# Interleave attention matmuls with the Q and V projections, and give the feed-forward down projection a second pair of PSUM banks

A Trainium2 kernel in raw Bass, reviewed for correctness before it was run.

## The reference

~~~python
import numpy as np
import jax
import jax.numpy as jnp
def _softmax(x, axis=-1):
    return jax.nn.softmax(x, axis=axis)
def _gelu(x):
    return jax.nn.gelu(x, approximate=True)
def _silu(x):
    return jax.nn.silu(x)
def _sigmoid(x):
    return jax.nn.sigmoid(x)
def _layernorm(x, axis=-1, eps=1e-05):
    m = jnp.mean(x, axis=axis, keepdims=True)
    v = jnp.var(x, axis=axis, keepdims=True)
    return (x - m) / jnp.sqrt(v + eps)
def _scatter_add(tgt, idx, src, axis=0):
    return tgt.at[idx].add(src)
def _segment_sum(src, seg, n):
    return jax.ops.segment_sum(src, seg, n)
kernel_name = 'mk_seq_preln_d1_jaxref_r4_31269d'
def setup_inputs(seed: int=0):
    np.random.seed(seed)
    _w = jnp.asarray
    def _L0_attn_setup():
        import jax, jax.numpy as jnp
        import numpy as np
        HIDDEN = 1024
        NUM_HEADS = 32
        HEAD_DIM = HIDDEN // NUM_HEADS
        def _fp8_roundtrip(x):
            return x.astype(jnp.float8_e4m3fn).astype(jnp.float32)
        key = jax.random.key(seed)
        ks = jax.random.split(key, 10)
        B, S = (2, 1024)
        hidden_states = jax.random.normal(ks[0], (B, S, HIDDEN), dtype=jnp.float32)
        scale = 0.02
        def lin(kw, kb):
            w = jax.random.normal(kw, (HIDDEN, HIDDEN), dtype=jnp.float32) * scale
            b = jax.random.normal(kb, (HIDDEN,), dtype=jnp.float32) * scale
            return (w, b)
        wq, bq = lin(ks[1], ks[2])
        wk, bk = lin(ks[3], ks[4])
        wv, bv = lin(ks[5], ks[6])
        wl, bl = lin(ks[7], ks[8])
        wq, bq = (_fp8_roundtrip(wq), _fp8_roundtrip(bq))
        wk, bk = (_fp8_roundtrip(wk), _fp8_roundtrip(bk))
        wv, bv = (_fp8_roundtrip(wv), _fp8_roundtrip(bv))
        return {'hidden_states': hidden_states, 'wq': wq, 'bq': bq, 'wk': wk, 'bk': bk, 'wv': wv, 'bv': bv, 'wl': wl, 'bl': bl}
    _L0_attn_in = _L0_attn_setup()
    def _L0_ffn_setup():
        import jax, jax.numpy as jnp
        import numpy as np
        NF4_CODE = jnp.array([-1.0, -0.6961928009986877, -0.5250730514526367, -0.39491748809814453, -0.28444138169288635, -0.18477343022823334, -0.09105003625154495, 0.0, 0.07958029955625534, 0.16093020141124725, 0.24611230194568634, 0.33791524171829224, 0.44070982933044434, 0.5626170039176941, 0.7229568362236023, 1.0], dtype=jnp.float32)
        BLOCKSIZE = 64
        def nf4_quant_dequant(w):
            shape = w.shape
            flat = w.reshape(-1, BLOCKSIZE)
            absmax = jnp.max(jnp.abs(flat), axis=1, keepdims=True)
            normalized = flat / jnp.where(absmax == 0, 1.0, absmax)
            bounds = (NF4_CODE[:-1] + NF4_CODE[1:]) * 0.5
            idx = jnp.searchsorted(bounds, normalized)
            return (NF4_CODE[idx] * absmax).reshape(shape)
        key = jax.random.key(seed)
        k1, k2, k3, kx = jax.random.split(key, 4)
        D, H = (1024, 2752)
        scale = 0.02
        w1 = jax.random.normal(k1, (H, D), jnp.float32) * scale
        w2 = jax.random.normal(k2, (H, D), jnp.float32) * scale
        w3 = jax.random.normal(k3, (D, H), jnp.float32) * scale
        x = jax.random.normal(kx, (2, 512, D), jnp.float32)
        return {'x': x, 'w1': w1, 'w2': w2, 'w3': w3}
    _L0_ffn_in = _L0_ffn_setup()
    _d = {'L0_attn_hidden_states': _L0_attn_in['hidden_states'], 'L0_attn_wq': _L0_attn_in['wq'], 'L0_attn_bq': _L0_attn_in['bq'], 'L0_attn_wk': _L0_attn_in['wk'], 'L0_attn_bk': _L0_attn_in['bk'], 'L0_attn_wv': _L0_attn_in['wv'], 'L0_attn_bv': _L0_attn_in['bv'], 'L0_attn_wl': _L0_attn_in['wl'], 'L0_attn_bl': _L0_attn_in['bl'], 'L0_ffn_w1': _L0_ffn_in['w1'], 'L0_ffn_w2': _L0_ffn_in['w2'], 'L0_ffn_w3': _L0_ffn_in['w3']}
    _x0 = _d['L0_attn_hidden_states']
    _d['L0_attn_hidden_states'] = jax.random.normal(jax.random.fold_in(jax.random.key(seed), 1), (1, 2048, 1024), dtype=_x0.dtype)
    del _x0
    return _d
def reference(L0_attn_hidden_states, L0_attn_wq, L0_attn_bq, L0_attn_wk, L0_attn_bk, L0_attn_wv, L0_attn_bv, L0_attn_wl, L0_attn_bl, L0_ffn_w1, L0_ffn_w2, L0_ffn_w3):
    def _L0_attn_ref(hidden_states, wq, bq, wk, bk, wv, bv, wl, bl):
        import jax, jax.numpy as jnp
        import numpy as np
        HIDDEN = 1024
        NUM_HEADS = 32
        HEAD_DIM = HIDDEN // NUM_HEADS
        def _fp8_roundtrip(x):
            return x.astype(jnp.float8_e4m3fn).astype(jnp.float32)
        B, S, E = hidden_states.shape
        H, D = (NUM_HEADS, HEAD_DIM)
        q = (hidden_states @ wq.T + bq).reshape(B, S, H, D)
        k = (hidden_states @ wk.T + bk).reshape(B, S, H, D)
        v = (hidden_states @ wv.T + bv).reshape(B, S, H, D)
        latent = hidden_states @ wl.T + bl
        scores = jnp.einsum('bshd,bstd->bsht', q, k) / np.sqrt(D).astype(np.float32)
        probs = jax.nn.softmax(scores, axis=-1)
        context = jnp.einsum('bsht,bstd->bshd', probs, v).reshape(B, S, E)
        return context
    def _L0_ffn_ref(x, w1, w2, w3):
        import jax, jax.numpy as jnp
        import numpy as np
        NF4_CODE = jnp.array([-1.0, -0.6961928009986877, -0.5250730514526367, -0.39491748809814453, -0.28444138169288635, -0.18477343022823334, -0.09105003625154495, 0.0, 0.07958029955625534, 0.16093020141124725, 0.24611230194568634, 0.33791524171829224, 0.44070982933044434, 0.5626170039176941, 0.7229568362236023, 1.0], dtype=jnp.float32)
        BLOCKSIZE = 64
        def nf4_quant_dequant(w):
            shape = w.shape
            flat = w.reshape(-1, BLOCKSIZE)
            absmax = jnp.max(jnp.abs(flat), axis=1, keepdims=True)
            normalized = flat / jnp.where(absmax == 0, 1.0, absmax)
            bounds = (NF4_CODE[:-1] + NF4_CODE[1:]) * 0.5
            idx = jnp.searchsorted(bounds, normalized)
            return (NF4_CODE[idx] * absmax).reshape(shape)
        dq1 = nf4_quant_dequant(w1)
        dq2 = nf4_quant_dequant(w2)
        dq3 = nf4_quant_dequant(w3)
        gate = jnp.einsum('bsd,hd->bsh', x, dq1)
        up = jnp.einsum('bsd,hd->bsh', x, dq2)
        h = jax.nn.silu(gate) * up
        return jnp.einsum('bsh,dh->bsd', h, dq3)
    x = L0_attn_hidden_states
    x = x + _L0_attn_ref(_layernorm(x, axis=-1), L0_attn_wq, L0_attn_bq, L0_attn_wk, L0_attn_bk, L0_attn_wv, L0_attn_bv, L0_attn_wl, L0_attn_bl)
    x = x + _L0_ffn_ref(_layernorm(x, axis=-1), L0_ffn_w1, L0_ffn_w2, L0_ffn_w3)
    return x
_drawn_inputs = setup_inputs
def setup_inputs(seed=0):
    import zlib
    import numpy as np
    out = dict(_drawn_inputs(seed))
    spreads = {}
    factors = {'L0_attn_bq': 32.693, 'L0_attn_bk': 22.291, 'L0_attn_bv': 8.0}
    for name, (base, spread) in spreads.items():
        noise = np.random.default_rng([zlib.crc32(name.encode()), seed]).standard_normal(out[name].shape)
        drawn = base * np.exp(spread * noise) if base else spread * noise
        out[name] = jnp.asarray(drawn.astype(out[name].dtype))
    for name, factor in factors.items():
        out[name] = (out[name] * factor).astype(out[name].dtype)
    return out
~~~

## The kernel before

This version passed the check below.

Parts that the change does not touch are left out, as marked.

~~~python
from contextlib import ExitStack
import numpy as np
import concourse.bass as bass
from concourse import mybir
F32 = mybir.dt.float32
F16 = mybir.dt.float16
I32 = mybir.dt.int32
I8 = mybir.dt.int8
ALU = mybir.AluOpType
ACT = mybir.ActivationFunctionType
AX = mybir.AxisListType
ALL_MAX = bass.bass_isa.ReduceOp.max
P = 128
QUAD = 32
BANK = 512
EPS = 1e-5
X_SCALE = 2.0 ** 10
TINY = 2.0 ** -60
EXPONENT_BITS = 0x7F800000
BLOCK = 64
NF4 = np.array([-1.0, -0.6961928009986877, -0.5250730514526367, -0.39491748809814453,
                -0.28444138169288635, -0.18477343022823334, -0.09105003625154495, 0.0,
# ... lines 23 to 25 left out
LEVELS = len(NF4) - 1
BOUNDS = (NF4[:-1] + NF4[1:]) * np.float32(0.5)
# ... lines 28 to 38 left out
COMPARE = [strict_compare(b) for b in BOUNDS]
GRID = 2.0 ** 25
HALF_STEP = [float(np.round((np.float64(NF4[i + 1]) - np.float64(NF4[i])) / 2 * GRID) / GRID)
             for i in range(LEVELS)]
SIGN_RING = 5
# ... lines 44 to 53 left out
def layer(nc, x, wq, bq, wk, bk, wv, bv, w1, w2, w3, out):
    TOK, E = x.shape[-2:]
    FF = w1.shape[0]
    HD = QUAD
    HEADS = E // HD
    C = E // P
    T = TOK // P
    SB = TOK // BANK
    FT = FF // P
    REST = FF - FT * P
    NB = E // BLOCK
    HALVES = E // BANK
    GROUP = 2
    UNITS = 3 * (FT + 1)
    x_dram = x.rearrange("a s e -> (a s) e")
    x1_dram = nc.dram_tensor("x1", [TOK, E], F32).ap()
    x2_hi_dram = nc.dram_tensor("x2_hi_dram", [TOK, E], F16).ap()
    x2_lo_dram = nc.dram_tensor("x2_lo_dram", [TOK, E], F16).ap()
    with ExitStack() as whole:
        def sem(name):
            return whole.enter_context(nc.semaphore(name))
        def keep(name, shape, dt=F32):
            return whole.enter_context(nc.sbuf_tensor(name, shape, dt))
        bank = whole.enter_context(nc.psum_tensor("bank", [P, 8, BANK], F32))
# ... lines 78 to 98 left out
def attention(nc, g):
    C, T, E, NB, FT, REST, HEADS, HD, HALVES = (g[k] for k in "C T E NB FT REST HEADS HD HALVES".split())
# ... lines 101 to 110 left out
    with ExitStack() as mine:
        def sb(name, shape, dt=F32):
            return mine.enter_context(nc.sbuf_tensor(name, shape, dt))
# ... lines 114 to 122 left out
        RING = 4
        FILLS = C * 2
        with nc.sbuf_tensor("w_raw", [P, 3, C, E], F32) as w_raw, nc.Block() as block:
# ... lines 126 to 144 left out
            def _(dve):
                for m in range(3):
# ... lines 147 to 158 left out
                    seq.wait(dve)
                    nc.vector.tensor_scalar(w_scale[:, col], inv_pow2[:, col], 2.0 ** 14, None, ALU.mult).then_inc(scale_set, 1)
                    dve.wait_ge(scale_set, m + 1)
                    for f in range(FILLS):
# ... lines 163 to 169 left out
            def _(act):
                for m in range(3):
                    act.wait_ge(scale_set, m + 1)
                    for f in range(FILLS):
# ... lines 174 to 176 left out
                        nc.scalar.activation(wT_hi[:, c, m, half * BANK:half * BANK + BANK], bank[:, n % RING],
                                             ACT.Copy, scale=w_scale[:, m:m + 1]).then_inc(w_hi_done, 1)
            @block.tensor
            def _(pe):
                pe.wait_ge(consts_set, 5 + LEVELS)
                for m in range(3):
                    pe.wait_ge(w_in[m], 16)
                    for f in range(FILLS):
                        n = m * FILLS + f
                        c, half = f // 2, f % 2
                        if n >= RING:
                            pe.wait_ge(w_lo_done, n - RING + 1)
                        for j in range(BANK // P):
                            t = half * (BANK // P) + j
                            last = nc.tensor.transpose(bank[:, n % RING, j * P:(j + 1) * P],
                                                       w_raw[:, m, t, c * P:(c + 1) * P], ident[:])
                        last.then_inc(w_turned, 1)
        bias = sb("bias", [P, 3, E])
        x_nat = sb("x_nat", [P, 2, E])
# ... lines 196 to 248 left out
        PROJ_RING = 4
# ... lines 250 to 252 left out
        TURN = 6
        quadrants = [slice(a * QUAD, (a + 1) * QUAD) for a in range(P // QUAD)]
        LOOP = (T - 4) // 2
        MARKS = 8
# ... lines 257 to 266 left out
        IN_LOOP = (5, 4)
        assert FT == 2 + 3 * LOOP + 1 and REST
        def looks(n, u, it):
            if it is not None:
                places = [u * IN_LOOP[0] + k for k in range(IN_LOOP[u])]
# ... lines 272 to 274 left out
        with nc.Block() as block:
            @block.sync
            def _(sp):
# ... lines 278 to 281 left out
                def load_ff(tile, m, j, rows):
# ... lines 283 to 286 left out
                    if m < 2:
                        sp.dma_start(ff_raw[0:rows], (w1, w2)[m][bass.ds(first, rows), :]).then_inc(ff_in, 16)
                    else:
                        sp.dma_start(ff_raw[:, 0:C * rows].rearrange("p (t h) -> p t h", t=C),
                                     w3.rearrange("(t p) h -> p t h", p=P)[:, :, bass.ds(first, rows)]).then_inc(ff_in, 16)
                def step(n, u, it, project=True, normalize=True, attend=True, end=True):
                    todo = looks(n, u, it)
                    if normalize and not (it is None and n + 2 >= T):
# ... lines 295 to 322 left out
            @block.gpsimd
            def _(pool):
                def step(n, u, it, project=True, normalize=True, attend=True, end=True):
                    if normalize:
                        inv_std(n + 1)
                    if end:
                        pool.wait_ge(ctx_ready, n - 1)
                        pool.wait_ge(res_in, 16 * (n - 1))
                        nc.gpsimd.tensor_tensor(x_res[:], x_res[:], flipped[:], ALU.add).then_inc(res_done, 1)
                        pool.wait_ge(var2_ready, n - 1)
                        nc.gpsimd.tensor_tensor(rstd2[:], var_eps2[:], power[:, 0:1], ALU.pow).then_inc(rstd2_ready, 1)
                def inv_std(n):
                    pool.wait_ge(var_ready, n + 1)
                    nc.gpsimd.tensor_tensor(rstd[:], var_eps[:], power[:, 0:1], ALU.pow).then_inc(rstd_ready, 1)
                inv_std(0)
                pool.memset(q_diag[:], 0.0).then_inc(diag_zero, 1)
                pool.memset(p_diag[:], 0.0).then_inc(diag_zero, 1)
                all_steps(pool, step)
            @block.vector
            def _(dve):
                def moments(rows, part, mv, ve, ready):
# ... lines 344 to 349 left out
                    seq.wait(dve)
                    nc.vector.tensor_scalar(ve[:], mv[:, 1:2], EPS, None, ALU.add).then_inc(ready, 1)
                def split_lo(n, lo, hi, hi_done, lo_done):
                    for h in range(2):
# ... lines 354 to 364 left out
                def evacuate(n, u, m, h):
                    i = 2 * m + h
                    cols = slice(h * BANK, (h + 1) * BANK)
                    dve.wait_ge(projected, 6 * n + i + 1)
                    nc.vector.scalar_tensor_tensor(qkv[:, m, cols], bank[:, (6 * u + i) % PROJ_RING], un_scale[:, m:m + 1],
                                                   bias[:, m, cols], ALU.mult, ALU.add).then_inc(evacuated, 1)
                def look_at(tile, m, j, rows):
# ... lines 372 to 380 left out
                    nc.vector.tensor_reduce(to, ff_raw[part, 0:blocks * BLOCK].rearrange("p (b e) -> p b e", e=BLOCK),
                                            AX.X, ALU.max, apply_absolute_value=True).then_inc(absmax_done, 1)
                def step(n, u, it, project=True, normalize=True, attend=True, end=True):
                    todo = looks(n, u, it)
                    def look():
# ... lines 386 to 391 left out
                    if end:
                        dve.wait_ge(context_done, n - 1)
                        seq.wait(dve)
                        seq.mark(nc.vector.tensor_tensor(probs[:], context, inv_sum[:].unsqueeze(2).to_broadcast([P, QUAD, HD]),
                                                         ALU.mult))
                        seq.wait(dve)
                        nc.vector.transpose(flipped[:].rearrange("p (h d) -> p d h", d=HD),
                                            probs[:].rearrange("p t d -> p d t")).then_inc(ctx_ready, 1)
                    if attend:
                        dve.wait_ge(evacuated, 6 * n)
                        nc.vector.transpose(vT[:].rearrange("p t d -> p d t"),
                                            qkv[:, 2].rearrange("p (h d) -> p d h", d=HD)).then_inc(v_ready, 1)
                    if normalize:
                        norm_apply(n + 1, 1 - u)
# ... lines 406 to 412 left out
                    if project:
                        evacuate(n, u, 0, 1)
                        dve.wait_ge(evacuated, 6 * n + 2)
                        if not (it is None and n == 0):
                            dve.wait_ge(q_placed, n)
                        nc.vector.transpose(qT[:].rearrange("p t h -> p h t"),
                                            qkv[:, 0].rearrange("p (h d) -> p h d", d=HD)).then_inc(q_ready, 1)
# ... lines 420 to 424 left out
                    if attend:
                        dve.wait_ge(scores_done, n)
                        seq.mark(nc.vector.tensor_reduce(row_max[:], scores, AX.X, ALU.max))
                        seq.wait(dve)
# ... lines 429 to 444 left out
                    if project:
                        evacuate(n, u, 1, 1)
                        dve.wait_ge(evacuated, 6 * n + 4)
                        nc.vector.transpose(kT[:].rearrange("p t h -> p h t"),
                                            qkv[:, 1].rearrange("p (h d) -> p h d", d=HD)).then_inc(k_ready, 1)
                    if end:
                        split_lo(n - 2, x2_lo, x2_hi, x2_hi_done, x2_lo_done)
# ... lines 452 to 471 left out
            def _(act):
                def split_hi(n, hi, turned, hi_done):
                    for h in range(2):
                        act.wait_ge(turned, 2 * n + h + 1)
                        nc.scalar.activation(hi[:, 4 * h:4 * h + 4].rearrange("p c s -> p (c s)"), bank[:, TURN + h],
                                             ACT.Copy, scale=X_SCALE).then_inc(hi_done, 1)
                def place(diag, compact, done):
                    for rows in quadrants:
                        last = nc.scalar.activation(diag[rows, :, rows], compact[rows].rearrange("p (t h) -> p t h", h=HEADS), ACT.Copy)
                    last.then_inc(done, 1)
                def step(n, u, it, project=True, normalize=True, attend=True, end=True):
                    if attend:
                        act.wait_ge(centered, n)
# ... lines 485 to 488 left out
                    if attend:
                        act.wait_ge(p_ready, n)
                        if end:
                            act.wait_ge(context_done, n - 1)
                        place(p_diag, flipped[:], p_placed)
                    if end:
                        act.wait_ge(x2_out, 32 * (n - 1))
                        split_hi(n - 2, x2_hi, x2_turned, x2_hi_done)
                    if project:
                        act.wait_ge(q_ready, n + 1)
                        if attend:
                            act.wait_ge(scores_done, n)
                        place(q_diag, qT[:].rearrange("p t h -> p (t h)"), q_placed)
                split_hi(0, xT_hi[:, 0], x_turned, x_hi_done)
                act.wait_ge(diag_zero, 2)
                all_steps(act, step)
            @block.tensor
            def _(pe):
                def turn(rows, done):
                    for h in range(2):
                        for c in range(4 * h, 4 * h + 4):
                            last = nc.tensor.transpose(bank[:, TURN + h, (c % 4) * P:(c % 4 + 1) * P], rows[:, c * P:(c + 1) * P], ident[:])
                        last.then_inc(done, 1)
                def project_one(n, u, it, m):
                    for h in range(2):
                        i = 2 * m + h
                        to = bank[:, (6 * u + i) % PROJ_RING]
                        cols = slice(h * BANK, (h + 1) * BANK)
                        if not (it is None and n == 0 and i < PROJ_RING):
                            pe.wait_ge(evacuated, 6 * n + i + 1 - PROJ_RING)
                        for c in range(C):
                            nc.tensor.matmul(to, xT_hi[:, u, c], wT_hi[:, c, m, cols], start=c == 0, stop=False)
                            nc.tensor.matmul(to, xT_hi[:, u, c], wT_lo[:, c, m, cols], start=False, stop=False)
                            last = nc.tensor.matmul(to, xT_lo[:, u, c], wT_hi[:, c, m, cols], start=False, stop=c == C - 1)
                        last.then_inc(projected, 1)
                def step(n, u, it, project=True, normalize=True, attend=True, end=True):
                    if project:
                        pe.wait_ge(x_lo_done, 2 * n + 2)
                        project_one(n, u, it, 0)
                    if attend:
                        pe.wait_ge(q_placed, n)
                        pe.wait_ge(k_ready, n)
                        if end:
                            pe.wait_ge(ctx_ready, n - 1)
                        for t in range(QUAD):
                            last = nc.tensor.matmul(scores[:, t], q_diag[:, t], kT[:, t], start=True, stop=True)
                        last.then_inc(scores_done, 1)
                    if normalize:
                        pe.wait_ge(normed, n + 2)
                        if end:
                            pe.wait_ge(x2_lo_done, 2 * (n - 1))
                        turn(x_nat[:, 1 - u], x_turned)
                    if project:
                        project_one(n, u, it, 1)
                    if end:
                        pe.wait_ge(normed2, n - 1)
                        if normalize:
                            pe.wait_ge(x_lo_done, 2 * (n + 2))
                        else:
                            pe.wait_ge(x2_lo_done, 2 * (n - 1))
                        turn(x_res[:], x2_turned)
                    if project:
                        project_one(n, u, it, 2)
                    if attend:
                        pe.wait_ge(p_placed, n)
                        pe.wait_ge(v_ready, n)
                        for t in range(QUAD):
                            last = nc.tensor.matmul(context[:, t], p_diag[:, t], vT[:, t], start=True, stop=True)
                        last.then_inc(context_done, 1)
                pe.wait_ge(normed, 1)
                turn(x_nat[:, 0], x_turned)
                all_steps(pe, step)
def feed_forward(nc, g):
    C, T, E, NB, FT, REST, SB, HALVES, GROUP, UNITS = (g[k] for k in "C T E NB FT REST SB HALVES GROUP UNITS".split())
    bank, ident, sem = g["bank"], g["ident"], g["sem"]
    absmax, compare_bias, power = (g[k] for k in "absmax compare_bias power".split())
    top, top_all, pow2, inv_pow2, w_scale, un_scale = (g[k] for k in "top top_all pow2 inv_pow2 w_scale un_scale".split())
    x1_dram, x2_hi_dram, x2_lo_dram, out = (g[k] for k in "x1_dram x2_hi_dram x2_lo_dram out".split())
    w1, w2, w3 = g["w1"], g["w2"], g["w3"]
    out_dram = out.rearrange("a s e -> (a s) e")
    GATE, UP, TURN, DOWN = 0, 2, 4, 6
    ROUNDS = (FT + 1) // GROUP
    ST_BLOCK = BANK // P
    UNIT = ((0, 0), (1, 0), (0, 1), (1, 1), (2, 0), (2, 1), (0, 2), (1, 2), (0, 3))
    AHEAD = 3
    WINDOWS = 6
    with ExitStack() as mine:
        def sb(name, shape, dt=F32):
            return mine.enter_context(nc.sbuf_tensor(name, shape, dt))
# ... lines 578 to 613 left out
        w_hi_done = sem("ffw_hi_done")
        w_lo_done = sem("ffw_lo_done")
        gate_done = sem("gate_done")
        up_done = sem("up_done")
        silu_done = sem("silu_done")
        hidden_done = [sem("hidden_done0"), sem("hidden_done1")]
        h_hi_done = sem("h_hi_done")
        h_lo_done = [sem("h_lo_done0"), sem("h_lo_done1")]
        down_read = [sem("down_read0"), sem("down_read1")]
        down_done = [sem("down_done0"), sem("down_done1")]
        summed = sem("summed")
        stored = sem("stored")
        def rows_of(m, size):
            return (size, E) if m < 2 else (P, C * size)
        def per_block(table, r, v, size):
            m, ahead = UNIT[v]
            rows, cols = rows_of(m, size)
            if size == P:
                part = table[:].rearrange("p t m b -> p (t m b)")[:, bass.ds((r * 2 + ahead) * (3 * NB) + m * NB, NB)]
            else:
                part = table[0:rows, r * 2 + ahead, m, 0:NB] if m < 2 else table[:, r * 2 + ahead, m, 0::P // size]
            return part.unsqueeze(2).to_broadcast([rows, cols // BLOCK, BLOCK])
        def rounds(eng, body):
            with eng.Fori(0, ROUNDS - 2) as r:
                body(r, (P, P, P, P))
# ... lines 639 to 651 left out
        def _(sp):
            def load(r, v, size):
# ... lines 654 to 661 left out
                if m < 2:
                    sp.dma_start(w_nat[0:rows, slot], (w1, w2)[m][bass.ds(first, rows), :]).then_inc(w_in[slot], 16)
                else:
                    sp.dma_start(w_nat[:, slot, 0:cols].rearrange("p (t h) -> p t h", t=C),
                                 w3.rearrange("(t p) h -> p t h", p=P)[:, :, bass.ds(first, size)]).then_inc(w_in[slot], 16)
            def body(r, sizes):
                for w in range(WINDOWS):
                    if size_of(AHEAD + w, sizes):
                        load(r, AHEAD + w, size_of(AHEAD + w, sizes))
            for v in range(2):
                load(0, v, P)
            for b in range(SB):
                tiles = slice(b * ST_BLOCK, (b + 1) * ST_BLOCK)
                for part, dram in ((x2T_hi, x2_hi_dram), (x2T_lo, x2_lo_dram)):
                    sp.dma_start(part[:, tiles].rearrange("p t c s -> p t (c s)"),
                                 dram.rearrange("(t p) f -> p t f", p=P)[:, tiles]).then_inc(x2_in[b], 16)
            load(0, 2, P)
            rounds(sp, body)
            for st in range(T):
                sp.wait_ge(down_read[0], (ROUNDS - 1) * T + st + 2)
                sp.wait_ge(summed, (ROUNDS - 1) * T + st + 1 + 2)
                sp.dma_start(out_dram[st * P:(st + 1) * P, :], acc[:, st]).then_inc(stored, 16)
            sp.wait_ge(stored, 16 * T)
        @block.gpsimd
        def _(pool):
            def divide(r, v, size):
                m, _ = UNIT[v]
                rows, cols = rows_of(m, size)
                slot = v % 2
                pool.wait_ge(w_in[slot], (r * 3 + v // 2 + 1) * 16)
                part = w_nat[0:rows, slot, 0:cols].rearrange("p (b e) -> p b e", e=BLOCK)
                nc.gpsimd.tensor_tensor(part, part, per_block(inv_absmax, r, v, size), ALU.mult).then_inc(divided, 1)
            def times_absmax(r, v, size):
                rows, cols = rows_of(UNIT[v][0], size)
                pool.wait_ge(sign_used, (r * 6 + v + 1) * LEVELS + SIGN_RING)
                part = codes[0:rows, v % 2, 0:cols].rearrange("p (b e) -> p b e", e=BLOCK)
                nc.gpsimd.tensor_tensor(part, part, per_block(absmax, r, v, size), ALU.mult).then_inc(rounded, 1)
            def hidden_lo(r, p, sb_, rows):
                tile, par = r * 2 + p, sb_ % 2
                cols = slice(sb_ * BANK, (sb_ + 1) * BANK)
                pool.wait_ge(h_hi_done, tile * SB + sb_ + 1)
                nc.gpsimd.tensor_tensor(hT_lo[0:rows, p, cols], hidden[0:rows, par], hT_hi[0:rows, p, cols],
                                        ALU.subtract).then_inc(h_lo_done[par], 1)
            def add_down(r, st):
                pool.wait_ge(acc_in, 16)
                pool.wait_ge(down_read[1], r * T + st + 2)
                nc.gpsimd.tensor_tensor(acc[:, st, BANK:], acc[:, st, BANK:], down_part[:, st % 2], ALU.add).then_inc(summed, 1)
            def body(r, sizes):
                for w in range(WINDOWS):
                    v = AHEAD + w
                    if w + 1 < WINDOWS and size_of(v + 1, sizes):
                        divide(r, v + 1, size_of(v + 1, sizes))
                    elif w + 1 == WINDOWS and sizes[3]:
                        divide(r + 1, AHEAD, sizes[3])
                    if w < 4:
                        hidden_lo(r, w // 2, w % 2 * 2, sizes[w // 2])
                        hidden_lo(r, w // 2, w % 2 * 2 + 1, sizes[w // 2])
                    else:
# ... lines 720 to 723 left out
            pool.sem_inc(summed, 2)
            pool.wait_ge(ff_max, 1)
            nc.gpsimd.partition_all_reduce(top_all[:], top[:], P, ALL_MAX).then_inc(ff_max_all, 1)
            pool.wait_ge(inv_ready, 1)
            divide(0, 0, P)
            pool.wait_ge(ff_floor, 1)
            nc.gpsimd.tensor_tensor(top_all[:, 3:4], pow2[:, 3:4], power[:, 1:2], ALU.pow).then_inc(ff_root, 1)
            for v in range(AHEAD):
                divide(0, v + 1, P)
                if v == 0:
                    pool.wait_ge(scaled, 1)
                times_absmax(0, v, P)
            rounds(pool, body)
        @block.scalar
        def _(act):
# ... lines 739 to 746 left out
            def turned_hi(r, v, size):
                m, ahead = UNIT[v]
                par = ahead % 2
                for h in range(HALVES):
                    act.wait_ge(w_turned, (r * 6 + v) * HALVES + h + 1)
                    dst, src = split_parts(w12T_hi, w3T_hi, m, par, h, size)
                    nc.scalar.activation(dst, src, ACT.Copy).then_inc(w_hi_done, 1)
            def silu(r, p, sb_, rows):
                tile, par = r * 2 + p, sb_ % 2
                act.wait_ge(gate_done, tile * SB + sb_ + 1)
                act.wait_ge(h_lo_done[par], tile * 2 + sb_ // 2 + 1)
                nc.scalar.activation(hidden[0:rows, par], bank[0:rows, GATE + par], ACT.Silu,
                                     scale=un_scale[0:rows, 0:1]).then_inc(silu_done, 1)
            def hidden_hi(r, p, sb_, rows):
                tile, par = r * 2 + p, sb_ % 2
                act.wait_ge(hidden_done[par], tile * 2 + sb_ // 2 + 2)
                nc.scalar.activation(hT_hi[0:rows, p, sb_ * BANK:(sb_ + 1) * BANK], hidden[0:rows, par], ACT.Copy).then_inc(h_hi_done, 1)
            def drain(r, st):
                act.wait_ge(down_done[1], r * T + st + 1)
                act.wait_ge(summed, r * T + st + 1)
                nc.scalar.activation(down_part[:, st % 2], bank[:, DOWN + 1], ACT.Copy,
                                     scale=un_scale[:, 2:3]).then_inc(down_read[1], 1)
            def body(r, sizes):
                for w in range(WINDOWS):
                    v = AHEAD + w
                    size, turn = size_of(v, sizes), size_of(v - 1, sizes)
                    if w < 4:
                        if size:
                            compare(r, v, size, range(0, LEVELS // 2 + 1))
                        silu(r, w // 2, w % 2 * 2, sizes[w // 2])
                        if turn:
                            turned_hi(r, v - 1, turn)
                        hidden_hi(r, w // 2, w % 2 * 2, sizes[w // 2])
# ... lines 780 to 785 left out
                    for i in range(tiles):
# ... lines 787 to 789 left out
                        if i == tiles // 2 - 1 and turn:
                            turned_hi(r, v - 1, turn)
            act.dma_start(acc[:], x1_dram.rearrange("(t p) e -> p t e", p=P)).then_inc(acc_in, 16)
            compare(0, 0, P, range(LEVELS))
            compare(0, 1, P, range(LEVELS))
# ... lines 795 to 799 left out
        def _(dve):
            V = nc.vector
            def sum_steps(r, v, size, ks):
# ... lines 803 to 805 left out
                for k in ks:
                    dve.wait_ge(sign_set, unit * LEVELS + k + 1)
                    part = signs[0:rows, ring(v, k), 0:cols]
                    if k == 0 and v >= 2:
                        dve.wait_ge(w_turned, (unit - 1) * HALVES)
                    for h, (done, credit) in enumerate(((left_sum, 0), (sign_used, SIGN_RING))):
                        half = slice(h * cols // 2, (h + 1) * cols // 2)
                        if k == 0:
                            V.tensor_scalar(total[:, half], part[:, half], HALF_STEP[0], None, ALU.mult).then_inc(done, 1)
                        else:
                            dve.wait_ge(done, unit * LEVELS + credit + k)
                            V.scalar_tensor_tensor(total[:, half], part[:, half], HALF_STEP[k], total[:, half],
                                                   ALU.mult, ALU.add).then_inc(done, 1)
            def turned_lo(r, v, size):
                m, ahead = UNIT[v]
                par = ahead % 2
                for h in range(HALVES):
                    dve.wait_ge(w_hi_done, (r * 6 + v) * HALVES + h + 1)
                    hi, src = split_parts(w12T_hi, w3T_hi, m, par, h, size)
                    lo, _ = split_parts(w12T_lo, w3T_lo, m, par, h, size)
                    V.tensor_tensor(lo, src, hi, ALU.subtract).then_inc(w_lo_done, 1)
            def hidden_value(r, p, sb_, rows):
                tile, par = r * 2 + p, sb_ % 2
                dve.wait_ge(silu_done, tile * SB + sb_ + 1)
                dve.wait_ge(up_done, tile * SB + sb_ + 1)
                V.scalar_tensor_tensor(hidden[0:rows, par], bank[0:rows, UP + par], un_scale[0:rows, 1:2], hidden[0:rows, par],
                                       ALU.mult, ALU.mult).then_inc(hidden_done[par], 1)
            def set_scales():
                def then(ins):
                    seq.mark(ins)
                    seq.wait(dve)
# ... lines 837 to 844 left out
                dve.wait_ge(ff_max_all, 1)
                V.tensor_scalar(pow2[:], top_all[:], TINY, None, ALU.max).then_inc(ff_floor, 1)
                dve.wait_ge(ff_root, 1)
                then(V.tensor_copy(pow2[:, 3:4], top_all[:, 3:4]))
                then(V.tensor_scalar(pow2[:].bitcast(I32), pow2[:].bitcast(I32), EXPONENT_BITS, None, ALU.bitwise_and))
                then(V.reciprocal(inv_pow2[:], pow2[:]))
                then(V.tensor_scalar(w_scale[:, 0:3], inv_pow2[:, 0:3], 2.0 ** 14, None, ALU.mult))
                for m in range(3):
                    last = V.tensor_scalar(absmax[:, :, m], absmax[:, :, m], w_scale[:, m:m + 1], None, ALU.mult)
                last.then_inc(scaled, 1)
                then(V.tensor_scalar(un_scale[:, 0:2], pow2[:, 0:2], 2.0 ** -14 / X_SCALE, None, ALU.mult))
                then(V.tensor_scalar(un_scale[:, 1:2], un_scale[:, 1:2], inv_pow2[:, 3:4], 2.0 ** -2, ALU.mult, ALU.mult))
                then(V.tensor_scalar(un_scale[:, 2:3], pow2[:, 2:3], pow2[:, 3:4], 2.0 ** (2 - 14), ALU.mult, ALU.mult))
            def add_down(r, st):
                dve.wait_ge(acc_in, 16)
                dve.wait_ge(down_done[0], r * T + st + 1)
                V.scalar_tensor_tensor(acc[:, st, 0:BANK], bank[:, DOWN], un_scale[:, 2:3], acc[:, st, 0:BANK],
                                       ALU.mult, ALU.add).then_inc(down_read[0], 1)
            def body(r, sizes):
                for w in range(WINDOWS):
                    v = AHEAD + w
                    size, turn = size_of(v, sizes), size_of(v - 1, sizes)
                    if w < 4:
                        if size:
                            sum_steps(r, v, size, range(0, LEVELS // 2))
                        hidden_value(r, w // 2, w % 2 * 2, sizes[w // 2])
                        if turn:
                            turned_lo(r, v - 1, turn)
                        if size:
# ... lines 874 to 876 left out
                    tiles = T // 2
                    for i in range(tiles):
                        st = (w - 4) * tiles + i
                        add_down(r, st)
                        if size:
                            sum_steps(r, v, size, range(i * LEVELS // tiles, (i + 1) * LEVELS // tiles))
                        if i == tiles // 2 - 1 and turn:
                            turned_lo(r, v - 1, turn)
            set_scales()
            for i in range(2):
                dve.sem_inc(hidden_done[i], 1)
                dve.sem_inc(h_lo_done[i], 1)
                dve.sem_inc(down_read[i], 1)
            dve.sem_inc(sign_used, SIGN_RING)
            sum_steps(0, 0, P, range(LEVELS))
            sum_steps(0, 1, P, range(LEVELS))
            turned_lo(0, 0, P)
            turned_lo(0, 1, P)
            sum_steps(0, 2, P, range(LEVELS))
            rounds(dve, body)
        @block.tensor
        def _(pe):
            def turn(r, v, size):
                m, _ = UNIT[v]
                unit, slot = r * 6 + v, v % 2
                pe.wait_ge(rounded, unit + 1)
                pe.wait_ge(w_lo_done, unit * HALVES)
                for h in range(HALVES):
                    for c in range(4 * h, 4 * h + 4):
                        if m < 2:
                            last = nc.tensor.transpose(bank[:, TURN + h, c % 4 * P:c % 4 * P + size],
                                                       codes[0:size, slot, c * P:(c + 1) * P], ident[0:size, 0:size])
                        else:
                            last = nc.tensor.transpose(bank[0:size, TURN + h, c % 4 * P:(c % 4 + 1) * P],
                                                       codes[:, slot, c * size:(c + 1) * size], ident[:])
                    last.then_inc(w_turned, 1)
            def gate_up(r, p, sb_, rows):
                tile, par = r * 2 + p, sb_ % 2
                toks = slice(sb_ * ST_BLOCK, (sb_ + 1) * ST_BLOCK)
                pe.wait_ge(x2_in[sb_], 32)
                pe.wait_ge(hidden_done[par], tile * 2 + sb_ // 2 + 1)
                for m, to, done in ((0, GATE, gate_done), (1, UP, up_done)):
                    if sb_ == 0:
                        pe.wait_ge(w_lo_done, (r * 6 + 2 * p + m + 1) * HALVES)
                    dst = bank[0:rows, to + par]
                    for c in range(C):
                        hi, lo = w12T_hi[:, p, m, c, 0:rows], w12T_lo[:, p, m, c, 0:rows]
                        nc.tensor.matmul(dst, hi, x2T_hi[:, toks, c], start=c == 0, stop=False)
                        nc.tensor.matmul(dst, hi, x2T_lo[:, toks, c], start=False, stop=False)
                        last = nc.tensor.matmul(dst, lo, x2T_hi[:, toks, c], start=False, stop=c == C - 1)
                    last.then_inc(done, 1)
            def down(r, st, rows):
                toks = slice(st * P, (st + 1) * P)
                if st % ST_BLOCK == 0:
                    sb_ = st // ST_BLOCK
                    pe.wait_ge(h_lo_done[sb_ % 2], (r * 2 + 1) * 2 + sb_ // 2 + 2)
                for h in range(HALVES):
                    cols = slice(h * BANK, (h + 1) * BANK)
                    pe.wait_ge(down_read[h], r * T + st + 1)
                    for p in range(GROUP):
                        k = slice(0, rows[p])
                        dst = bank[:, DOWN + h]
                        nc.tensor.matmul(dst, hT_hi[k, p, toks], w3T_hi[k, p, cols], start=p == 0, stop=False)
                        nc.tensor.matmul(dst, hT_hi[k, p, toks], w3T_lo[k, p, cols], start=False, stop=False)
                        last = nc.tensor.matmul(dst, hT_lo[k, p, toks], w3T_hi[k, p, cols], start=False, stop=p == GROUP - 1)
                    last.then_inc(down_done[h], 1)
            def body(r, sizes):
                for w in range(WINDOWS):
                    v = AHEAD - 1 + w
                    size = size_of(v, sizes)
                    if w < 4:
                        gate_up(r, w // 2, w % 2 * 2, sizes[w // 2])
                        if size:
                            turn(r, v, size)
                        gate_up(r, w // 2, w % 2 * 2 + 1, sizes[w // 2])
                        continue
                    if w == 4:
                        pe.wait_ge(w_lo_done, (r * 6 + 6) * HALVES)
                    for i in range(T // 2):
                        down(r, (w - 4) * (T // 2) + i, sizes[0:GROUP])
# ... lines 957 to 961 left out
_INS = ["L0_attn_hidden_states", "L0_attn_wq", "L0_attn_bq", "L0_attn_wk", "L0_attn_bk", "L0_attn_wv", "L0_attn_bv",
        "L0_ffn_w1", "L0_ffn_w2", "L0_ffn_w3"]
def kernel(**inputs):
# ... lines 965 to 968 left out
    for name in _INS:
        a = np.ascontiguousarray(inputs[name])
        arrays[f"in_{name}"] = a
        args.append(nc.dram_tensor(f"in_{name}", a.shape, mybir.dt.from_np(a.dtype), kind="ExternalInput").ap())
    shape = arrays["in_L0_attn_hidden_states"].shape
    out = nc.dram_tensor("out", shape, F32, kind="ExternalOutput").ap()
# ... lines 975 to 978 left out
~~~

## The change

In the attention phase, the 32 small score matmuls are spread four at a time through the second half of the Q projection. The 32 context matmuls go through the second half of the V projection in the same way, so TensorE has dense work between them. In the feed-forward phase, odd token tiles of the down projection use the par-0 gate and up banks, which are idle at that point. The down projection then runs two tiles ahead of its readers, and the `down_read` credit and the waits of Pool and SP on it move up by one.

~~~diff
--- before.py
+++ after.py
@@ -508,9 +508,9 @@
                     for h in range(2):
                         for c in range(4 * h, 4 * h + 4):
                             last = nc.tensor.transpose(bank[:, TURN + h, (c % 4) * P:(c % 4 + 1) * P], rows[:, c * P:(c + 1) * P], ident[:])
                         last.then_inc(done, 1)
-                def project_one(n, u, it, m):
+                def project_one(n, u, it, m, between=None):
                     for h in range(2):
                         i = 2 * m + h
                         to = bank[:, (6 * u + i) % PROJ_RING]
                         cols = slice(h * BANK, (h + 1) * BANK)
@@ -519,21 +519,38 @@
                         for c in range(C):
                             nc.tensor.matmul(to, xT_hi[:, u, c], wT_hi[:, c, m, cols], start=c == 0, stop=False)
                             nc.tensor.matmul(to, xT_hi[:, u, c], wT_lo[:, c, m, cols], start=False, stop=False)
                             last = nc.tensor.matmul(to, xT_lo[:, u, c], wT_hi[:, c, m, cols], start=False, stop=c == C - 1)
-                        last.then_inc(projected, 1)
+                            if h == 1 and between:
+                                if c == C - 1:
+                                    last.then_inc(projected, 1)
+                                between(c * QUAD // C, (c + 1) * QUAD // C)
+                        if not (h == 1 and between):
+                            last.then_inc(projected, 1)
                 def step(n, u, it, project=True, normalize=True, attend=True, end=True):
+                    def score(first, last):
+                        if first == 0:
+                            pe.wait_ge(q_placed, n)
+                            pe.wait_ge(k_ready, n)
+                            if end:
+                                pe.wait_ge(ctx_ready, n - 1)
+                        for t in range(first, last):
+                            ins = nc.tensor.matmul(scores[:, t], q_diag[:, t], kT[:, t], start=True, stop=True)
+                        if last == QUAD:
+                            ins.then_inc(scores_done, 1)
+                    def mix(first, last):
+                        if first == 0:
+                            pe.wait_ge(p_placed, n)
+                            pe.wait_ge(v_ready, n)
+                        for t in range(first, last):
+                            ins = nc.tensor.matmul(context[:, t], p_diag[:, t], vT[:, t], start=True, stop=True)
+                        if last == QUAD:
+                            ins.then_inc(context_done, 1)
                     if project:
                         pe.wait_ge(x_lo_done, 2 * n + 2)
-                        project_one(n, u, it, 0)
-                    if attend:
-                        pe.wait_ge(q_placed, n)
-                        pe.wait_ge(k_ready, n)
-                        if end:
-                            pe.wait_ge(ctx_ready, n - 1)
-                        for t in range(QUAD):
-                            last = nc.tensor.matmul(scores[:, t], q_diag[:, t], kT[:, t], start=True, stop=True)
-                        last.then_inc(scores_done, 1)
+                        project_one(n, u, it, 0, score if attend else None)
+                    elif attend:
+                        score(0, QUAD)
                     if normalize:
                         pe.wait_ge(normed, n + 2)
                         if end:
                             pe.wait_ge(x2_lo_done, 2 * (n - 1))
@@ -547,15 +564,11 @@
                         else:
                             pe.wait_ge(x2_lo_done, 2 * (n - 1))
                         turn(x_res[:], x2_turned)
                     if project:
-                        project_one(n, u, it, 2)
-                    if attend:
-                        pe.wait_ge(p_placed, n)
-                        pe.wait_ge(v_ready, n)
-                        for t in range(QUAD):
-                            last = nc.tensor.matmul(context[:, t], p_diag[:, t], vT[:, t], start=True, stop=True)
-                        last.then_inc(context_done, 1)
+                        project_one(n, u, it, 2, mix if attend else None)
+                    elif attend:
+                        mix(0, QUAD)
                 pe.wait_ge(normed, 1)
                 turn(x_nat[:, 0], x_turned)
                 all_steps(pe, step)
 def feed_forward(nc, g):
@@ -622,8 +635,10 @@
         down_read = [sem("down_read0"), sem("down_read1")]
         down_done = [sem("down_done0"), sem("down_done1")]
         summed = sem("summed")
         stored = sem("stored")
+        def down_bank(st, h):
+            return bank[:, DOWN + h] if st % 2 == 0 else bank[:, (GATE, UP)[h]]
         def rows_of(m, size):
             return (size, E) if m < 2 else (P, C * size)
         def per_block(table, r, v, size):
             m, ahead = UNIT[v]
@@ -677,9 +692,9 @@
                                  dram.rearrange("(t p) f -> p t f", p=P)[:, tiles]).then_inc(x2_in[b], 16)
             load(0, 2, P)
             rounds(sp, body)
             for st in range(T):
-                sp.wait_ge(down_read[0], (ROUNDS - 1) * T + st + 2)
+                sp.wait_ge(down_read[0], (ROUNDS - 1) * T + st + 3)
                 sp.wait_ge(summed, (ROUNDS - 1) * T + st + 1 + 2)
                 sp.dma_start(out_dram[st * P:(st + 1) * P, :], acc[:, st]).then_inc(stored, 16)
             sp.wait_ge(stored, 16 * T)
         @block.gpsimd
@@ -703,9 +718,9 @@
                 nc.gpsimd.tensor_tensor(hT_lo[0:rows, p, cols], hidden[0:rows, par], hT_hi[0:rows, p, cols],
                                         ALU.subtract).then_inc(h_lo_done[par], 1)
             def add_down(r, st):
                 pool.wait_ge(acc_in, 16)
-                pool.wait_ge(down_read[1], r * T + st + 2)
+                pool.wait_ge(down_read[1], r * T + st + 3)
                 nc.gpsimd.tensor_tensor(acc[:, st, BANK:], acc[:, st, BANK:], down_part[:, st % 2], ALU.add).then_inc(summed, 1)
             def body(r, sizes):
                 for w in range(WINDOWS):
                     v = AHEAD + w
@@ -763,9 +778,9 @@
                 nc.scalar.activation(hT_hi[0:rows, p, sb_ * BANK:(sb_ + 1) * BANK], hidden[0:rows, par], ACT.Copy).then_inc(h_hi_done, 1)
             def drain(r, st):
                 act.wait_ge(down_done[1], r * T + st + 1)
                 act.wait_ge(summed, r * T + st + 1)
-                nc.scalar.activation(down_part[:, st % 2], bank[:, DOWN + 1], ACT.Copy,
+                nc.scalar.activation(down_part[:, st % 2], down_bank(st, 1), ACT.Copy,
                                      scale=un_scale[:, 2:3]).then_inc(down_read[1], 1)
             def body(r, sizes):
                 for w in range(WINDOWS):
                     v = AHEAD + w
@@ -857,9 +872,9 @@
                 then(V.tensor_scalar(un_scale[:, 2:3], pow2[:, 2:3], pow2[:, 3:4], 2.0 ** (2 - 14), ALU.mult, ALU.mult))
             def add_down(r, st):
                 dve.wait_ge(acc_in, 16)
                 dve.wait_ge(down_done[0], r * T + st + 1)
-                V.scalar_tensor_tensor(acc[:, st, 0:BANK], bank[:, DOWN], un_scale[:, 2:3], acc[:, st, 0:BANK],
+                V.scalar_tensor_tensor(acc[:, st, 0:BANK], down_bank(st, 0), un_scale[:, 2:3], acc[:, st, 0:BANK],
                                        ALU.mult, ALU.add).then_inc(down_read[0], 1)
             def body(r, sizes):
                 for w in range(WINDOWS):
                     v = AHEAD + w
@@ -885,9 +900,9 @@
             set_scales()
             for i in range(2):
                 dve.sem_inc(hidden_done[i], 1)
                 dve.sem_inc(h_lo_done[i], 1)
-                dve.sem_inc(down_read[i], 1)
+                dve.sem_inc(down_read[i], 2)
             dve.sem_inc(sign_used, SIGN_RING)
             sum_steps(0, 0, P, range(LEVELS))
             sum_steps(0, 1, P, range(LEVELS))
             turned_lo(0, 0, P)
@@ -914,8 +929,11 @@
                 tile, par = r * 2 + p, sb_ % 2
                 toks = slice(sb_ * ST_BLOCK, (sb_ + 1) * ST_BLOCK)
                 pe.wait_ge(x2_in[sb_], 32)
                 pe.wait_ge(hidden_done[par], tile * 2 + sb_ // 2 + 1)
+                if p == 0 and sb_ == 0:
+                    for h in range(HALVES):
+                        pe.wait_ge(down_read[h], r * T + 2)
                 for m, to, done in ((0, GATE, gate_done), (1, UP, up_done)):
                     if sb_ == 0:
                         pe.wait_ge(w_lo_done, (r * 6 + 2 * p + m + 1) * HALVES)
                     dst = bank[0:rows, to + par]
@@ -929,14 +947,16 @@
                 toks = slice(st * P, (st + 1) * P)
                 if st % ST_BLOCK == 0:
                     sb_ = st // ST_BLOCK
                     pe.wait_ge(h_lo_done[sb_ % 2], (r * 2 + 1) * 2 + sb_ // 2 + 2)
+                if st == 1:
+                    pe.wait_ge(hidden_done[0], (r * 2 + 1) * 2 + 3)
                 for h in range(HALVES):
                     cols = slice(h * BANK, (h + 1) * BANK)
                     pe.wait_ge(down_read[h], r * T + st + 1)
                     for p in range(GROUP):
                         k = slice(0, rows[p])
-                        dst = bank[:, DOWN + h]
+                        dst = down_bank(st, h)
                         nc.tensor.matmul(dst, hT_hi[k, p, toks], w3T_hi[k, p, cols], start=p == 0, stop=False)
                         nc.tensor.matmul(dst, hT_hi[k, p, toks], w3T_lo[k, p, cols], start=False, stop=False)
                         last = nc.tensor.matmul(dst, hT_lo[k, p, toks], w3T_hi[k, p, cols], start=False, stop=p == GROUP - 1)
                     last.then_inc(down_done[h], 1)
~~~

## The check

The check is the build for the chip, then a run in the instruction-level simulator with its race detector on. The run must end, and the outputs must be finite and agree with the reference within bounds. The ways it can end:

A. it passes
B. a data race: two accesses to the same memory (SBUF, PSUM or DRAM) that nothing orders, a PSUM bank conflict among them
C. a semaphore race: a wait that different increments can meet, or an increment or clear that is not ordered with a wait and can change what the wait sees
D. deadlock or hang: instructions wait on each other for ever, whether the build finds the cycle, the simulator stops, or the run times out
E. NaN or inf turns up in an output or on the way
F. wrong values: finite, but they differ from the reference by more than the check allows
G. a read of memory that was never written or still holds another tile's data, or an access out of bounds
H. the build refuses the kernel: no space, an operand or instruction that the hardware rules do not allow, or a check of the builder such as low-precision accumulation
I. the chip stops the program with an error

## The review, before the run

**Delayed `projected` signals (deadlock).** Two increments now sit behind new waits.

`projected` 6n+2 comes after the waits for `q_placed` n, `k_ready` n and `ctx_ready` n-1.
- `q_placed` n is the last act of ScalarE's step n-1.
- `k_ready` n comes from VectorE's step n-1.
- `ctx_ready` n-1 is near the top of VectorE's step n, under `if end:`. It needs only `context_done` n-1 from the previous PE step.
- VectorE first consumes 6n+2 at `evacuate(n, u, 0, 1)`, which is later. There is no cycle.

`projected` 6n+6 comes after `p_placed` n and `v_ready` n.
- `v_ready` precedes every evacuation of step n.
- The line that increments `p_ready` is not shown, but its place can be derived. ScalarE waits for `p_ready` before `split_hi(n - 2, x2_hi, ...)`, and VectorE's `split_lo(n - 2, ...)` needs that result. The old version passed, so `p_ready` precedes `split_lo`.
- The lines just before `split_lo` are `evacuate(n, u, 1, 1)` and the `kT` transpose, so `p_ready` comes before them too. The V evacuations come after K in ring order. There is no cycle.

**Open accumulation groups.** Projection groups use banks 0–3 and the turns use 6–7. The scores and the context, 1024 fp32 each, can only share banks 4–5. The Trainium skill's PSUM page says that a starting matmul clears written-bits only in its own bank and quadrants. The inserted `start=True` matmuls therefore leave the open projection sum alone.

**Counts.** With C=8, `between` covers 0–4 up to 28–32. `projected` still gets one increment per half, and `scores_done` and `context_done` one per step. Steps without projection use the `elif` branches.

**Buffers reused in attention.** `q_diag`, `kT`, `p_diag` and `vT` keep their `scores_done` and `context_done` guards. Both increments sit on the last matmul of their series, and PE completes in order.

**Down-bank ring.** T=16 and ROUNDS=11. The credit is `dve.sem_inc(down_read[i], 2)`.
- Tile st waits for rT+st+1 = 2+rT+(st-2)+1, which is the read of tile st-2, the last user of the same bank.
- At st=0 the wait rT+1 covers tile 14 of the previous round.
- Pool waits for rT+st+3, which is drain st itself.
- SP's last wait is 160+15+3=178, and the total is 2+176=178.

**Gate/up to down handover (banks 0 and 2).** The last par-0 use is p=1, sb=2. Its `hidden_value` brings `hidden_done[0]` to 1+(2r+1)·2+2, exactly the `(r * 2 + 1) * 2 + 3` awaited at st==1. That VectorE operation reads the up bank and runs after `silu_done`, so ScalarE's read of the gate bank is covered too. PE already waits for `w_lo_done` unit 5 before `down`, and VectorE issues that after this `hidden_value`, so the new wait cannot block. Banks 1 and 3 are not borrowed.

**Down to next gate/up.** PE waits for both `down_read` semaphores at rT+2, which is all 16 reads of round r-1. Those drains need `summed` and the previous round's `down_done`, and nothing from PE's new round. At r=0 the credit of 2 satisfies the wait.

**Semaphore order.** `down_read[1]` is raised by VectorE once and then by ScalarE. ScalarE's first drain follows `down_done[1]`, which follows PE's wait on VectorE's credit. Every threshold therefore has one possible meeting increment. `h_lo_done` already had a seed from another engine.

**Other buffers.** `down_part` is still guarded by `summed` (tile st-2). `hT_*` and `w3T_*` are rewritten only after later PE work in program order. The 64-row last tile changes only the contraction length in `down`, so the full 128-partition output is still written before it is read.

**Numerics.** Each sum keeps its operands and its order, and only the PSUM address changes.

The place that deserves the least trust is `mix` inside `project_one(n, u, it, 2, ...)`, because the lines that produce `p_ready` are out of view. The ScalarE ordering closes it.

A 89%, B 3%, C 2%, D 4%, E 0.3%, F 0.7%, G 0.3%, H 0.5%, I 0.2%

Forecast: A

## The result

The version passed the check.

## Which parts matter

Each of these was run through the same check:

- the change without its part at lines 681 to 707 (from `sp.wait_ge(down_read[0], (ROUNDS - 1) * T + st + 2)`) of the kernel before: failed with a data race ("RaceCondition: Single-core race (core 0) / READ(down_part) without proper synchronization with prior op WRITE(down_part) which is Activation instruction #392, but this READ is only synchronized with Activation instructions through #390. / Prior Instruction I-4326 : ACT Activation wait:S[summed]>=R[Activation_tmp_4322] out=[dt.float32@down_part_set:[[1024, 128], [1, 512]]] in=[dt.float32@bank_set+3584:[[4096, 128], [1, 512]], 0, dt.float32@un_scale_set+2:[[4, 128], [1, 1]], 0] func=ActivationFunctionType.Copy  update:S[down_read1]++1")

## Why

**The credit and its reader.** `dve.sem_inc(down_read[i], 2)` replaces a seed of 1, so every consumer that counts real reads must wait for one more.

Before drain st lands, `down_read[1]` stands at 2 + rT + st. The new `pool.wait_ge(down_read[1], r * T + st + 3)` needs drain st itself. The old `+ 2` would be met by drain st-1, while `down_part[:, st % 2]` is still to be written.

The run without the part at lines 681 to 707 decides this. It failed with "READ(down_part) without proper synchronization with prior op WRITE(down_part) which is Activation instruction #392, but this READ is only synchronized with Activation instructions through #390". The write named there reads `bank_set+3584`. That is 7 × 512, so it is bank 7, `DOWN + 1`, and the drain belongs to an even tile.

That part also holds the raised SP wait, `(ROUNDS - 1) * T + st + 3`. With T = 16 and ROUNDS = 11 its last threshold is 178, and the total is 2 + 176 = 178. With `+ 2` a store could start before VectorE's add of its own tile. The run stopped at `down_part` and does not show this half separately (not run).

**The ring of down banks.** `down_bank(st, h)` alternates banks 6 and 7 with banks 0 and 2. PE's `pe.wait_ge(down_read[h], r * T + st + 1)` is unchanged, but with the seed of 2 it now means that tile st-2 has been read. Except at st = 1, treated next, that tile is the last user of the same bank. The same seed with one pair of banks would let PE overwrite an unread tile (not run).

A seed left at 1 would hang at the first `gate_up`. PE would wait there for `r * T + 2` = 2, and the reads that raise the count follow a `down` that PE issues later (not run).

**Borrowing banks 0 and 2.** The first borrowed tile is st = 1. `pe.wait_ge(hidden_done[0], (r * 2 + 1) * 2 + 3)` equals 4r + 5. The seed gives 1, and each of the 2r + 2 tiles up to then gives two increments, so the last `hidden_value` on par 0 meets the wait exactly. That operation reads the up bank after `silu_done`, which covers ScalarE's read of the gate bank. One less would not by itself cover that read. PE's older wait for `(r * 6 + 6) * HALVES` on `w_lo_done` covers it as well, because VectorE issues that `turned_lo` after this `hidden_value`, so the new wait looks redundant in this order (not run).

**Giving them back.** The new wait in `gate_up` at `p == 0 and sb_ == 0` asks for rT + 2 on both `down_read` semaphores. That is all 16 reads of every earlier round. No other wait shown before that matmul covers the last odd tile, so its absence should race (not run).

**The interleaved attention matmuls.** `score` and `mix` keep the old waits, at `first == 0`, and the old single increment, at `last == QUAD`. With C = 8 they run four at a time.

By elimination (the lines that define `scores` and `context` are left out above), their `start=True` falls in banks 4 and 5, while the open projection sum is in banks 0 to 3. By the Trainium skill's PSUM page, a starting matmul clears written-bits only in its own bank, so the open sum keeps adding.

The second-half `projected` increments now come behind waits on ScalarE and VectorE. The `score` waits depend on work ahead of VectorE's matching `evacuate`. For `mix`, the `p_ready` line is left out above. The ScalarE order `p_ready`, `split_hi`, then VectorE's `split_lo`, places it before the V evacuations. The pass agrees with that.

**Not settled.** Only one part was left out in a run. Whether each other new wait is needed rests on the counting here.

## On a chip

By the Trainium skill's PSUM page, two engines on one bank and quadrant at once raise an error on the chip, and a spoilt accumulation group gives wrong numbers with no error; the code orders the borrowed banks by semaphores on the instructions that write and read them and keeps the inserted matmuls out of the open sum's bank, but no chip run is shown. Whether the denser matmul stream and the second pair of banks save time is not shown by anything above.

## The review in hindsight

The forecast was right. The deciding step was taking the new credit through every consumer: "Pool waits for rT+st+3, which is drain st itself", and for SP the total of 178 against 178. The run without those raised waits failed with a race on `down_part`, the buffer that this wait protects.

The bank handovers were also worked out with numbers in both directions, which is what closed the risk of a PSUM race.

The review placed its least trust in `mix`, where the producer of `p_ready` is left out, and closed it through the order of `split_hi` and `split_lo`. The pass bears that out. The review did not spell out what the old `+ 2` would have allowed, but its count implies it. No real flaw stands out.

## What to carry to other kernels

When a ring is deepened by raising a semaphore's seed, list every wait on that semaphore and recount each one. The producer's wait may stay as it is if the ring has really gained that many slots, and a slot borrowed from another user must be checked for a handover in both directions, while each consumer that means "this item is done" must rise by the same amount; the run without the raised consumer waits raced on the buffer one step downstream. When matmuls of another group are put inside an open accumulation group, check that the two lie in different PSUM banks, because a starting matmul clears the written-bits of its bank in the quadrants it writes.
